# A change to a kernel

A Trainium2 kernel in raw Bass. Each change is traced through the code before it is run; then its result is given, and at the end why.

## The inputs

The reference program's inputs, by name, type and shape:

~~~text
x: float32 [8, 128, 128]
ctx_1024: float32 [8, 120, 128]
L0_attn_Wqkv: float32 [384, 128]
L0_attn_Wg: float32 [16, 128]
L0_attn_bg: float32 [16]
L0_attn_Wb: float32 [16, 128]
L0_attn_bb: float32 [16]
L0_attn_Wout: float32 [128, 128]
L0_xattn_Wq: float32 [128, 128]
L0_xattn_bq: float32 [128]
L0_xattn_Wk: float32 [128, 128]
L0_xattn_bk: float32 [128]
L0_xattn_Wv: float32 [128, 128]
L0_xattn_bv: float32 [128]
L0_xattn_Wo: float32 [128, 128]
L0_xattn_bo: float32 [128]
L0_ffn_W1: float32 [128, 512]
L0_ffn_b1: float32 [512]
L0_ffn_quantum_phases: float32 [512]
L0_ffn_quantum_weights_real: float32 [512]
L0_ffn_quantum_weights_imag: float32 [512]
L0_ffn_W2: float32 [512, 128]
L0_ffn_b2: float32 [128]
L1_attn_W_in: float32 [128, 512]
L1_attn_b_in: float32 [512]
L1_attn_W_x: float32 [256, 32]
L1_attn_b_x: float32 [32]
L1_attn_W_dt: float32 [256, 256]
L1_attn_b_dt: float32 [256]
L1_attn_W_out: float32 [256, 128]
L1_attn_b_out: float32 [128]
L1_attn_A_log: float32 [256, 16]
L1_attn_D_param: float32 [256]
L1_xattn_gamma_media: float32 [128]
L1_xattn_beta_media: float32 [128]
L1_xattn_gamma_lat: float32 [128]
L1_xattn_beta_lat: float32 [128]
L1_xattn_Wq: float32 [128, 1024]
L1_xattn_bq: float32 [1024]
L1_xattn_Wkv: float32 [128, 2048]
L1_xattn_bkv: float32 [2048]
L1_xattn_Wo: float32 [1024, 128]
L1_xattn_bo: float32 [128]
L1_ffn_W_r: float32 [128, 128]
L1_ffn_W_k: float32 [128, 128]
L1_ffn_W_v: float32 [128, 128]
L1_ffn_mu_r: float32 [128]
L1_ffn_mu_k: float32 [128]
~~~

## The kernel

This version passes the check below. Parts that the changes do not touch are left out, as marked.

~~~python
from contextlib import ExitStack
import numpy as np
import concourse.bass as bass
from concourse import mybir
F32 = mybir.dt.float32
BF16 = mybir.dt.bfloat16
ALU = mybir.AluOpType
ACT = mybir.ActivationFunctionType
AX = mybir.AxisListType
P = 128
B, T, D = 8, 128, 128
BT = B * T
HB = B // 2
# ... lines 14 to 17 left out
TC = 120
# ... lines 19 to 22 left out
DI = 256
NH = DI // P
NS = 16
XH = 8
KV = TC + T
EPS = 1e-5
TWO_PI = float(2 * np.pi)
PI_F = float(np.nextafter(np.float32(np.pi), np.float32(0)))
ROUND = 1.5 * 2.0 ** 23
PACKS = {
    "first": [("w_qkvgb", 3 * D + 2 * H), ("gate_bias", 2), ("xT", BT), ("ident", P)],
    "early": [("w_out0", D), ("wq0", D), ("wk0", D), ("wv0", D), ("wo0", D), ("bq0", 1), ("bk0", 1),
              ("bv0", 1), ("mask_k", NK), ("mask_v", D), ("ctxT", B * TC)],
# ... lines 36 to 52 stand in the diff
    "act3_second": ("gated", 2 * NF),
}
# ... lines 55 to 60 left out
def decoder(nc, first, x, early, context, fold, late, rows, out):
    with ExitStack() as ctx:
        sems = {}
        def S(name):
            name = RIDES[name][0] if name in RIDES else name
            if name not in sems:
                sems[name] = ctx.enter_context(nc.semaphore(name))
            return sems[name]
        def after(name, n):
            return S(name), RIDES[name][1] + n
        def sb(name, shape, dt=F32):
            return ctx.enter_context(nc.sbuf_tensor(name, shape, dt))
        where, tiles = {}, {}
# ... lines 74 to 78 left out
        def W(name):
            pack, at, w = where[name]
            return tiles[pack][:, at:at + w]
        row_in = sb("rows_in", [P, len(ROWS), D])
        pick = sb("pick_wide", [3 * 2 * NS, NS, P], BF16)
        ident = W("ident")
        xrow = sb("xrow", [P, 2, B, D])
        xres = sb("xres", [P, B, D])
# ... lines 87 to 89 left out
        kvT = sb("kvT", [P, B, KV])
        kv_ctx = sb("kv_ctx", [P, B, D])
# ... lines 92 to 100 left out
        cstats = sb("cstats", [P, B, 6])
        cmv = sb("cmv", [P, B, 2])
        cveps = sb("cveps", [P, B])
        crstd = sb("crstd", [P, B])
        mhalf = sb("mhalf", [P, B])
        lat_rstd = sb("lat_rstd", [P, B])
        mean_rstd = sb("mean_rstd", [P, B])
        cmean_rstd = sb("cmean_rstd", [P, B])
        table = sb("table", [P, 1])
        neg_a = sb("neg_a", [P, NH, NS])
# ... lines 111 to 120 stand in the diff
        class Arena:
            def __init__(self):
# ... lines 123 to 127 left out
        def bank(k, n=1):
            return ps[:, k * BANK:(k + n) * BANK]
# ... lines 130 to 135 left out
        square = A(2 * T * DH)
# ... lines 137 to 175 left out
        k_ps = bank(0, 2).rearrange("p (t j) -> p t j", j=DH)
# ... lines 177 to 212 left out
        NK4 = NH * NS
        NQ = 2 * NK4
        y_bank = bank(0)
        c_rows = nc.dram_tensor("c_rows_dram", (NS, BT), F32).ap()
        def cols(g):
            return slice(g * HW, (g + 1) * HW)
        def at_step(q):
            return q // NK4, q % NK4 // NS, q % NS
        def chain(q):
            return bank(1 + q % 3)
# ... lines 223 to 228 stand in the diff
                [arena[:, 2 * NH * BT + k * HW:2 * NH * BT + (k + 1) * HW] for k in range(XH)]]
        s5_p = A(2 * 2 * KV).rearrange("p (n h k) -> p n h k", n=2, h=2)
# ... lines 231 to 238 left out
        gate6 = arena[:, 2 * BT + B:3 * BT + B]
        w_now = tiles["early"][:, 0:2 * D].rearrange("p (n c) -> p n c", n=2)
        w_prev = tiles["early"][:, 2 * D:4 * D].rearrange("p (n c) -> p n c", n=2)
        turned6, key6 = (6, 4, 2), (7, 5, 3)
# ... lines 243 to 259 left out
        def substitute_ps(tt, then, i):
            n, left = NC - NP, C - 1 - i
            terms = sub_t[:, 0:n * left * 2 * DH].rearrange("p (c t n) -> p c t n", c=n, t=left)
            then(tt(terms, low[:, own, i + 1:, i:i + 1].to_broadcast([P, n, left, 2 * DH]),
                    X_ps[:, own, i:i + 1].to_broadcast([P, n, left, 2 * DH]), ALU.mult))
            return tt(X_ps[:, own, i + 1:], X_ps[:, own, i + 1:], terms, ALU.subtract)
        block = ctx.enter_context(nc.Block())
        @block.sync
        def _(sp):
# ... lines 269 to 278 stand in the diff
                sp.wait_ge(S("xdbl"), g + 1)
                sp.dma_start(c_rows[:, cols(g)], bc_f[NS:2 * NS, cols(g)]).then_inc(S(f"c_stored{g}"), 16)
                for q in range(g * NK4, (g + 1) * NK4):
                    sp.wait_ge(S(f"c_stored{g}"), 16)
                    if q >= NBUF:
                        sp.wait_ge(S("read_out"), q - NBUF + 1)
                    sp.dma_start(c_wide[:, q % NBUF], c_rows[q % NS, cols(g)].partition_broadcast(P)).then_inc(S(f"c_wide{q % NBUF}"), 16)
            for b, end in PARTS:
                sp.wait_ge(S("normed"), normed(6, end))
                sp.dma_start(out[b:end].rearrange("b t c -> t b c"), xrow[:, 0, b:end]).then_inc(S("stored"), 16)
            sp.wait_ge(S("stored"), len(PARTS) * 16)
        @block.vector
        def _(ve):
            count = [0]
            def step(ins):
                count[0] += 1
                ins.then_inc(S("vector_step"), 1)
            def join():
                ve.wait_ge(S("vector_step"), count[0])
            def then(ins):
                step(ins)
                join()
            tt, stt, ts = nc.vector.tensor_tensor, nc.vector.scalar_tensor_tensor, nc.vector.tensor_scalar
            def add_residual(n, g, acc):
                h = slice(g * HB, (g + 1) * HB)
                if n == 1:
                    ve.wait_ge(S("x_in"), 16)
# ... lines 306 to 309 left out
            def norms(halves):
                last = None
                for n, g, src, dst, make in halves:
# ... lines 313 to 318 left out
                    ts(veps[:, g * HB:(g + 1) * HB], mv[:, g * HB:(g + 1) * HB, 1], EPS, None, ALU.add).then_inc(S("var"), 1)
# ... lines 320 to 324 left out
            def statistics(batches, src):
# ... lines 326 to 330 left out
                join()
            def norm_finish(n, part, batches, src, dst):
                ve.wait_ge(S("rstd"), halves(n, part))
                for b in batches:
                    ts(dst[:, b], src[:, b], mv[:, b, 0:1], rstd[:, b:b + 1],
                       ALU.subtract, ALU.mult).then_inc(S("normed"), 1)
                ve.wait_ge(S("normed"), normed(n, batches[-1] + 1))
# ... lines 338 to 343 stand in the diff
                    ve.wait_ge(S("gates"), 2)
                nc.vector.tensor_reduce(norm2[n], square[:, n * T * DH:(n + 1) * T * DH].rearrange("p (t j) -> p t j", j=DH),
                                        AX.X, ALU.add).then_inc(S("square_sum"), 1)
                ve.wait_ge(S("square_sum"), n + 1)
# ... lines 348 to 353 stand in the diff
                   inv[:, h].unsqueeze(2).to_broadcast([P, T, DH]), ALU.mult).then_inc(S("unit"), 1)
            ve.wait_ge(S("gates"), 2)
            ve.wait_ge(S("v_turned"), 1)
            ve.wait_ge(S("unit"), 2)
            raw = bank(6, 2).rearrange("p (j c t) -> p c t j", j=DH, t=C)
            tt(v_ps[:, own], raw[:, own], beta[:, own].unsqueeze(3).to_broadcast([P, NC - NP, C, DH]),
# ... lines 360 to 362 left out
            ve.wait_ge(*after("k_ps", 1))
# ... lines 364 to 379 left out
            ve.wait_ge(*after("w_ps", 1))
# ... lines 381 to 492 left out
            def fraction(k):
# ... lines 494 to 498 left out
                stt(turns, whole, ROUND, turns, ALU.subtract, ALU.subtract).then_inc(S("fraction"), 1)
            def gate3(k):
                ve.wait_ge(S("sine"), k + 1)
                for m in range(2):
                    f = 2 * (k % 2) + m
                    ang = s3_ang[:, k, m * 512:(m + 1) * 512]
                    stt(ang, ang, s3_cf[:, f:f + 1], bank(s3_banks[k] + m), ALU.mult, ALU.add).then_inc(S("gated"), 1)
            def rectified(k):
                for m in range(2):
                    f = 2 * (k % 2) + m
                    ts(s3_act[1][:, f], s3_ang[:, k, m * 512:(m + 1) * 512], W("b1")[:, f:f + 1], 0.0,
                       ALU.add, ALU.max).then_inc(S("act3_second"), 1)
# ... lines 511 to 519 left out
            gate3(2)
            gate3(3)
# ... lines 522 to 535 stand in the diff
                return tt(bc_r[0:32, cols(g)], bc_f[0:32, cols(g)], bc_parts[0:32, cols(g)], ALU.subtract)
            def b_low(g):
# ... lines 538 to 541 left out
            then(ts(dtu[:, 0, h0], bank(4), 1.0, None, ALU.add))
            stt(dtu[:, 0, h0], dtu[:, 0, h0], 1.0, bank(4), ALU.subtract, ALU.subtract).then_inc(S("dt_lost"), 1)
# ... lines 544 to 552 left out
            tt(dt[:, 0, h0], bank(5), dt[:, 0, h0], ALU.add).then_inc(S("dt"), 1)
            ve.wait_ge(S("dt"), 1)
            then(tt(dtu[:, 0, h0], dt[:, 0, h0], u4[:, 0, h0], ALU.mult))
            def drive_of(q):
                g, n, s = at_step(q)
                ve.wait_ge(S("b_mm"), q + 1)
                if s == 0 and q:
                    ve.wait_ge(S("dtu_ready"), q // NS)
                tt(chain(q), dtu[:, n, cols(g)], chain(q), ALU.mult).then_inc(S("drive"), 1)
            def scan_of(q):
# ... lines 563 to 566 left out
                nc.vector.tensor_tensor_scan(hist[:, q % NBUF], fade[:, q % NFADE], chain(q), 0.0,
                                             ALU.mult, ALU.add).then_inc(S("scan"), 1)
# ... lines 569 to 637 left out
            def add5(b):
# ... lines 639 to 641 left out
                tt(xrow[:, 1, b], out5_bank(b), xres[:, b], ALU.add).then_inc(S("y5_out"), 1)
            def stat5(b):
# ... lines 644 to 646 left out
                for first, last in PARTS:
                    if b == last - 1:
                        ts(veps[:, first:last], mv[:, first:last, 1], EPS, None, ALU.add).then_inc(S("var"), 1)
            def finish5(part):
                norm_finish(5, part, range(*PARTS[part]), xrow[:, 1], xrow[:, 1])
            def gated_residual(part):
                first, last = PARTS[part]
# ... lines 654 to 662 stand in the diff
                ts(veps[:, first:last], mv[:, first:last, 1], EPS, None, ALU.add).then_inc(S("var"), 1)
            def finish6(part):
                norm_finish(6, part, range(*PARTS[part]), xrow[:, 0], xrow[:, 0])
            for k in range(2, NU):
# ... lines 667 to 679 left out
                if k >= 6 and k % 4 == 2:
                    add5(k // 4 - 1)
# ... lines 682 to 697 stand in the diff
            def step(ins):
                count[0] += 1
                ins.then_inc(S("pool_step"), 1)
            def join():
                po.wait_ge(S("pool_step"), count[0])
            def then(ins):
                step(ins)
                join()
            tt, ts = nc.gpsimd.tensor_tensor, nc.gpsimd.tensor_scalar
            nc.gpsimd.memset(low, 0.0).then_inc(S("cleared"), 1)
            nc.gpsimd.memset(att, 0.0).then_inc(S("cleared"), 1)
            nc.gpsimd.memset(mhalf[:], -0.5).then_inc(S("cleared"), 1)
# ... lines 710 to 723 left out
            tt(gcum, decay[:, :, :, 0], alpha[:, :, 0:1].to_broadcast([P, NC, C]), ALU.mult).then_inc(S("decayed"), 1)
            po.wait_ge(S("decayed"), 2)
            then(tt(bgcum, gcum, beta, ALU.mult))
            ts(bgcum, bgcum, -1.0, None, ALU.mult).then_inc(S("decayed"), 1)
            tt(bdecay, decay, beta.unsqueeze(3).to_broadcast([P, NC, C, C]), ALU.mult).then_inc(S("decayed"), 1)
# ... lines 729 to 797 left out
            ts(s3_th, s3_th, PI_F, -PI_F, ALU.min, ALU.max).then_inc(S("theta"), 1)
# ... lines 799 to 801 left out
            ts(s3_bias, s3_bias, 1 / TWO_PI, None, ALU.mult).then_inc(S("theta"), 1)
            po.wait_ge(S("rows_in"), 16)
# ... lines 804 to 813 left out
            ts(s3_cf, s3_cf, 0.1, None, ALU.mult).then_inc(S("gate_factor"), 1)
            power(2, 0)
            residual_half(3, 0, row_in[:, ROWS.index("b2")])
            power(2, 1)
            po.wait_ge(S("projected"), 2 * B + HB)
            residual_half(3, 1, row_in[:, ROWS.index("b2")])
            power(3, 0)
            nc.gpsimd.memset(fade.rearrange("p n (b t) -> p (n b) t", t=T)[:, :, 0:1], 0.0).then_inc(S("fade_zero"), 1)
# ... lines 822 to 831 stand in the diff
                return dt_e[:, m % 2, cols(m // 2)]
            def dt_of(m):
                return dt[:, m % 2, cols(m // 2)]
            def softplus(m, part):
# ... lines 836 to 848 left out
                if part == 4:
                    join()
                    po.wait_ge(S("dt_log"), m + 1)
                    tt(dt_of(m), dt_of(m), dt_l[:, m - 1], ALU.add).then_inc(S("dt"), 1)
# ... lines 853 to 856 left out
            def latent_scale(g):
                h = slice(g * HB, (g + 1) * HB)
                po.wait_ge(S("rstd"), halves(4, g))
                then(tt(lat_rstd[:, h], rstd[:, h], rstd[:, h], ALU.mult))
# ... lines 861 to 876 stand in the diff
                    po.wait_ge(S("turned"), 3 * B + HB * (g + 1))
                    step(tt(kv_lat[:, h], kv_lat[:, h], row_in[:, ROWS.index("g_lat")].unsqueeze(1).to_broadcast([P, HB, D]), ALU.mult))
                else:
                    join()
                    tt(kv_lat[:, h], kv_lat[:, h], row_in[:, ROWS.index("be_lat")].unsqueeze(1).to_broadcast([P, HB, D]),
                       ALU.add).then_inc(S("kv_lat"), 1)
            for q in range(NQ - 1):
# ... lines 884 to 893 left out
                if q == NK4 + 9:
                    po.wait_ge(S("fold_bo_sum"), 1)
                    tt(fold_bo[:], fold_bo[:], row_in[:, ROWS.index("bo1")], ALU.add).then_inc(S("fold_bo"), 1)
                if q == NK4 + 6:
                    power(4, 0)
                    then(ts(mean_rstd[:, 0:HB], mv[:, 0:HB, 0], -1.0, None, ALU.mult))
                    po.wait_ge(S("rstd"), halves(4, 0))
# ... lines 901 to 910 stand in the diff
                    scaled_latents(0, 1)
                if q == NK4 + 20:
                    po.wait_ge(S("fold_bo"), 1)
                    residual_half(5, 0, fold_bo[:])
                if q == NK4 + 22:
                    residual(4, 1, row_in[:, ROWS.index("b_out")])
# ... lines 917 to 921 left out
            ts(omm[:, 0:1], W("mu_k"), -1.0, 1.0, ALU.mult, ALU.add).then_inc(S("one_minus_mu"), 1)
            ts(omm[:, 1:2], W("mu_r"), -1.0, 1.0, ALU.mult, ALU.add).then_inc(S("one_minus_mu"), 1)
            po.wait_ge(S("one_minus_mu"), 2)
            for n, (w, mu) in enumerate((("w_k", "mu_k"), ("w_r", "mu_r"))):
                ts(w_now[:, n], W(w), W(mu), None, ALU.mult).then_inc(S("w_mixed"), 1)
                ts(w_prev[:, n], W(w), omm[:, n:n + 1], None, ALU.mult).then_inc(S("w_mixed"), 1)
            po.wait_ge(S("seen_used"), NQ)
            nc.gpsimd.memset(xpad[:, :, 0:1], 0.0).then_inc(S("xpad"), 1)
            for n, part in ORDER[ORDER.index((5, 0)):]:
                first, last = PARTS[part]
                po.wait_ge(S("var"), halves(n, part))
                tt(rstd[:, first:last], veps[:, first:last], mhalf[:, first:last], ALU.pow).then_inc(S("rstd"), 1)
        @block.scalar
        def _(ac):
            act = nc.scalar.activation
            tables = [0]
            def table_of(function):
                if tables[0]:
                    ac.wait_ge(S("table"), tables[0])
                act(table[:], ident[:, 0:1], function, bias=float(function == ACT.Ln)).then_inc(S("table"), 1)
                tables[0] += 1
            def columns_out(n, g):
                ac.wait_ge(S("turned"), (n - 1) * B + HB * (g + 1))
                act(xcol[:, g * HB:(g + 1) * HB], turned_bank(n, g).rearrange("p (b t) -> p b t", b=HB),
                    ACT.Copy).then_inc(S("xcol"), 1)
            for b in range(0, B, 2):
                ac.wait_ge(S("qkv_mm"), b + 1)
                act(qkvt[:, :, b], bank(b)[:, 0:3 * D + 2 * H].rearrange("p (n h) -> p n h", h=H), ACT.Copy).then_inc(S("qkv_even"), 1)
            ac.wait_ge(S("gates_turned"), 1)
            for n, dst in enumerate((gates[:, 0:T], gates[:, T:])):
                act(dst, bank(4)[:, n * T:(n + 1) * T], ACT.Sigmoid, bias=W("gate_bias")[:, n:n + 1]).then_inc(S("gates"), 1)
            for n in range(2):
                ac.wait_ge(S("kq_turned"), n + 1)
                act(square[:, n * T * DH:(n + 1) * T * DH].rearrange("p (t j) -> p t j", j=DH),
                    bank(2 * n, 2).rearrange("p (j t) -> p t j", j=DH), ACT.Square).then_inc(S("square"), 1)
# ... lines 957 to 962 stand in the diff
            ac.wait_ge(S("beta_v"), 1)
            act(w_ps[:, own], X[:, own, :, DH:], ACT.Copy).then_inc(S("w_ps"), 1)
# ... lines 965 to 970 stand in the diff
            ac.wait_ge(S("k_end"), 1)
            act(kend_ps, Kend.rearrange("p c t j -> p c j t"), ACT.Copy).then_inc(S("kend_ps"), 1)
            ac.wait_ge(S("cleared"), 4)
            at = 0
            for t in range(C):
                k, n = (6, at) if t < C - 1 else (7, 0)
                if t == C - 1:
                    ac.wait_ge(S("solved"), 1)
                    act(U[:, 0], v_ps[:, 0].rearrange("p t i -> p i t"), ACT.Copy).then_inc(S("u_first"), 1)
                    act(X[:, 1:NC - NP, :, 0:DH], v_ps[:, 1:NC - NP], ACT.Copy).then_inc(S("u_first"), 1)
                ac.wait_ge(S("att_mm"), 1 if t < C - 1 else 2)
                act(att[:, :, t, 0:t + 1], bank(k)[:, n:n + NC * (t + 1)].rearrange("p (c i) -> p c i", i=t + 1),
                    ACT.Copy).then_inc(S("att_raw"), 1)
                at += NC * (t + 1)
            def outputs_out(g):
                n = (NR - g) * C
                ac.wait_ge(S("o_mm"), NR * (g + 1) - g)
                act(osb.rearrange("p (i t) -> p i t", i=DH)[:, :, g * NR * C:g * NR * C + n],
                    bank(6 + g)[:, 0:n * DH].rearrange("p (t i) -> p i t", i=DH), ACT.Copy).then_inc(S("osb"), 1)
            for c in range(NC - 1):
                if c == NC - 2:
                    outputs_out(0)
                if c == 1:
                    ac.wait_ge(*after("u_first", 2))
                if c == NC - NP - 1:
                    ac.wait_ge(S("solved_last"), 1)
                    act(w_ps[:, lent], X[:, lent, :, DH:], ACT.Copy).then_inc(S("w_ps"), 1)
                if c:
                    if c >= 3:
                        ac.wait_ge(S("u_ready"), 2 * (c - 2))
                    act(u_terms[:, c % 2, :, :, DH], X[:, c, :, 0:DH].rearrange("p t i -> p i t"), ACT.Copy).then_inc(S("u0_laid"), 1)
# ... lines 1002 to 1043 left out
            def angle(k, blocks=(0, 1)):
                for m in blocks:
                    f = 2 * (k % 2) + m
                    ac.wait_ge(S("hid_mm"), 2 * k + m + 1)
                    act(s3_ang[:, k, m * 512:(m + 1) * 512], bank(s3_banks[k] + m), ACT.Identity,
                        bias=s3_bias[:, f:f + 1], scale=0.1 / TWO_PI).then_inc(S("angle"), 1)
            def rectified(k):
                for m in range(2):
                    f = 2 * (k % 2) + m
                    ac.wait_ge(S("gated"), 2 * k + m + 1)
                    act(s3_act[0][:, f], s3_ang[:, k, m * 512:(m + 1) * 512], ACT.Relu,
                        bias=W("b1")[:, f:f + 1]).then_inc(S("act3"), 1)
# ... lines 1056 to 1097 left out
            def fading(q):
# ... lines 1099 to 1103 left out
                act(fade[:, q % NFADE].rearrange("p (b t) -> p b t", t=T)[:, :, 1:],
                    dt[:, n, cols(g)].rearrange("p (b t) -> p b t", t=T)[:, :, 1:], ACT.Exp,
                    scale=neg_a[:, n, s:s + 1]).then_inc(S("fade"), 1)
# ... lines 1107 to 1122 left out
            def latents_out(g):
                ac.wait_ge(S("turned"), 3 * B + HB * (g + 1))
                act(kvT[:, g * HB:(g + 1) * HB, TC:], bank(6 + g).rearrange("p (b t) -> p b t", b=HB), ACT.Identity,
                    bias=W("be_lat"), scale=W("g_lat")).then_inc(S("kvT_lat"), 1)
            def query_out(g, h):
                ac.wait_ge(S("q5_mm"), g * XH + h + 1)
                act(s5_q[g][h], bank(6 + h % 2), ACT.Identity,
                    bias=fold_bq[:, h:h + 1], scale=float(D) ** -0.5).then_inc(S("q5"), 1)
# ... lines 1131 to 1155 left out
            for q in range(NQ):
# ... lines 1157 to 1161 left out
                if q == 3:
                    for k in range(2):
                        ac.wait_ge(S("fold_vo_mm"), 4 * (k + 1))
                        act(fold_vo[:, 4 * k:4 * k + 4], bank(4 + k).rearrange("p (h c) -> p h c", h=4), ACT.Copy).then_inc(S("fold_vo"), 1)
# ... lines 1166 to 1179 left out
                if q == 19:
                    ac.wait_ge(S("bc_left"), 2)
                    act(bc_parts[32:64, cols(1)], bc_r[0:32, cols(1)], ACT.Copy)
                    act(bc_mid[0:32, cols(1)], bc_r[0:32, cols(1)], ACT.Copy).then_inc(S("bc_mid"), 1)
# ... lines 1184 to 1188 left out
                if q % NK4 == NS + 2:
                    g = q // NK4
                    ac.wait_ge(S("seen_used"), g * NK4 + NS)
                    act(yg[:, 0, cols(g)], y_bank, ACT.Copy).then_inc(S("y0_out"), 1)
                if q == 24:
# ... lines 1194 to 1196 left out
                    gate_in(1, 0, 6)
# ... lines 1198 to 1212 stand in the diff
                        act(xrow[:, 0, b], xrow[:, 0, b], ACT.Identity, bias=mean_rstd[:, b:b + 1],
                            scale=rstd[:, b:b + 1]).then_inc(S("normed"), 1)
                if q == NK4 + 9:
                    ac.wait_ge(S("lat_rstd"), 1)
                    ac.wait_ge(S("normed"), normed(4, HB))
                    for b in range(HB):
                        act(kv_lat[:, b], xrow[:, 0, b], ACT.Copy, scale=lat_rstd[:, b:b + 1]).then_inc(S("normed"), 1)
                if q == NK4 + 11:
# ... lines 1221 to 1231 stand in the diff
                    exponentials(0)
                if q == NK4 + 27:
# ... lines 1234 to 1243 left out
            def columns6_out(part):
                first, last = PARTS[part]
                ac.wait_ge(S("turned"), 4 * B + last)
                act(xpad[:, first:last, 1:], bank(turned6[part])[:, 0:(last - first) * T].rearrange("p (b t) -> p b t", t=T),
                    ACT.Copy).then_inc(S("xpad"), 1)
            def square6(part):
                first, last = PARTS[part]
                kg = kact[:, first * T:last * T]
                ac.wait_ge(S("k6_mm"), part + 1)
# ... lines 1253 to 1262 stand in the diff
                if k <= NU:
                    turned_out(k - 1)
# ... lines 1265 to 1268 left out
                mixed_out(k - 2)
                if 10 <= k < 10 + XH:
# ... lines 1271 to 1285 stand in the diff
            xT = W("xT").rearrange("p (b t) -> p b t", b=B)
            def stay_awake(n, k):
                for _ in range(n):
                    mm(bank(k)[:, 0:256], ident, W("xT")[:, 0:256], start=True, stop=True)
            def turn_half(n, g):
                for b in range(g * HB, (g + 1) * HB):
                    pe.wait_ge(S("normed"), normed(n, b + 1))
                    turn(turned_bank(n, g)[:, b % HB * T:(b % HB + 1) * T], xrow[:, n % 2, b], ident).then_inc(S("turned"), 1)
# ... lines 1294 to 1303 left out
            for n, (k, sem) in ((0, (1, "kq_turned")), (1, (0, "kq_turned")), (3, (2, "v_turned"))):
# ... lines 1305 to 1473 left out
            def output4(g, k, batches):
                pe.wait_ge(S("y_gated"), NH * (g + 1))
# ... lines 1476 to 1480 left out
            def turn_latents(g):
                for b in range(g * HB, (g + 1) * HB):
                    pe.wait_ge(S("normed"), normed(7, b + 1))
                    turn(bank(6, 2)[:, b * T:(b + 1) * T], kv_lat[:, b], ident).then_inc(S("turned"), 1)
            def query(g, h):
# ... lines 1486 to 1488 left out
                mm(bank(6 + h % 2), fold_qk[:, h], kvT[:, g * HB:(g + 1) * HB, TC:], start=True, stop=True).then_inc(S("q5_mm"), 1)
            def similar(u):
# ... lines 1491 to 1493 left out
                if u == 0:
                    pe.wait_ge(S("kvT_ctx"), 2)
# ... lines 1496 to 1500 left out
            def turn_probabilities(u):
# ... lines 1502 to 1504 left out
                for h in range(2):
                    turn(turned5_bank(u)[0:TC, h * T:(h + 1) * T], s5_p[:, u % 2, h, 0:TC], ident)
                    ins = turn(turned5_bank(u)[:, (2 + h) * T:(3 + h) * T], s5_p[:, u % 2, h, TC:], ident)
                ins.then_inc(S("probT5_mm"), 1)
# ... lines 1509 to 1515 stand in the diff
                    pe.wait_ge(S("kv_lat"), b // HB + 1)
                pe.wait_ge(S("probT5"), u + 1)
                mm(mixed5_bank(u), kv_ctx[0:TC, b], s5_pT[0:TC, u % 2, 0:2 * T], start=True, stop=False)
                mm(mixed5_bank(u), kv_lat[:, b], s5_pT[:, u % 2, 2 * T:], start=False, stop=True).then_inc(S("z5_mm"), 1)
            def output5(u):
                b, h = u // 4, 2 * (u % 4)
                pe.wait_ge(S("z5"), u + 1)
                if u == 0:
                    pe.wait_ge(S("y_gated"), 2 * NH)
# ... lines 1525 to 1531 left out
            def turn6(part):
                first, last = PARTS[part]
                for b in range(first, last):
                    pe.wait_ge(S("normed"), normed(5, b + 1))
                    turn(bank(turned6[part])[:, (b - first) * T:(b - first + 1) * T], xrow[:, 1, b], ident).then_inc(S("turned"), 1)
            def mix6(part):
                first, last = PARTS[part]
                pe.wait_ge(*after("w_mixed", 4))
                pe.wait_ge(S("xpad"), part + 2)
                k6 = bank(key6[part])[:, 0:(last - first) * T]
                mm(k6, w_now[:, 0], xpad[:, first:last, 1:], start=True, stop=False)
                mm(k6, w_prev[:, 0], xpad[:, first:last, 0:T], start=False, stop=True).then_inc(S("k6_mm"), 1)
                for b in range(first, last):
                    r6 = bank(turned6[part])[:, (b - first) * D:(b - first + 1) * D]
                    mm(r6, xpad[:, b, 1:], w_now[:, 1], start=True, stop=False)
                    mm(r6, xpad[:, b, 0:T], w_prev[:, 1], start=False, stop=True).then_inc(S("r6_mm"), 1)
            def out6(part):
                first, last = PARTS[part]
# ... lines 1550 to 1563 left out
            for q in range(NQ):
# ... lines 1565 to 1586 left out
                if q == 12:
                    pe.wait_ge(S("u_in"), 2 * NH)
# ... lines 1589 to 1603 left out
                if q == 20:
                    pe.wait_ge(S("dt_relu"), 3)
                    project4(NH + 1, 0, 6, "z_mm")
                if q == 21:
                    pe.wait_ge(S("bc_high"), 2)
                    project4(NH, 1, 7, "z_mm")
# ... lines 1610 to 1617 stand in the diff
                        last = mm(bank(5)[:, D:2 * D], W("bv1")[:, h:h + 1].to_broadcast([P, P]), fo[:, h],
# ... lines 1619 to 1624 stand in the diff
                    stay_awake(1, 7)
                if q == NK4 + 10:
# ... lines 1627 to 1637 stand in the diff
                    similar(0)
                if q == NK4 + 25:
# ... lines 1640 to 1648 left out
            for k in range(2, NU + 3):
# ... lines 1650 to 1660 left out
                    turn_latents(1)
                if 9 <= k < 9 + XH:
# ... lines 1663 to 1671 stand in the diff
            mix6(1)
            turn6(2)
            out6(1)
            mix6(2)
            out6(2)
_INS = ["first", "x", "early", "context", "fold", "late", "rows"]
def layout(i):
    i = {k: np.asarray(v) for k, v in i.items()}
    def col(v):
        return v.reshape(-1, P).T
# ... lines 1682 to 1691 left out
    v = {
# ... lines 1693 to 1703 left out
        "wo1": blocks(i["L1_xattn_Wo"]), "bq1": col(i["L1_xattn_bq"]), "bv1": col(i["L1_xattn_bkv"][XH * D:]),
        "w1": i["L0_ffn_W1"], "b1": col(i["L0_ffn_b1"]), "theta": col(i["L0_ffn_quantum_phases"]),
        "w_re": col(i["L0_ffn_quantum_weights_real"]), "w_im": col(i["L0_ffn_quantum_weights_imag"]),
        "w2": blocks(i["L0_ffn_W2"]),
        "w_in": i["L1_attn_W_in"], "b_in": col(i["L1_attn_b_in"]), "w_x": blocks(i["L1_attn_W_x"]),
        "w_dt": blocks(i["L1_attn_W_dt"]), "b_dt": col(i["L1_attn_b_dt"]), "w_out": blocks(i["L1_attn_W_out"]),
# ... lines 1710 to 1715 stand in the diff
    }
    packs = {p: np.ascontiguousarray(np.concatenate([v[n] for n, _ in cols], 1)) for p, cols in PACKS.items()}
# ... lines 1718 to 1724 stand in the diff
    import concourse.bacc as bacc
# ... lines 1726 to 1737 left out
~~~

## The check

Each version is built for the chip and then run in the instruction-level simulator with its race detector on. The run must end, and the outputs must be finite and agree with the reference within bounds. A version can fail by a data race, a semaphore race, a deadlock, NaN or inf, wrong values, a read of memory that it has not written, or a refusal by the build. The simulator fills memory that was never written with NaN and refuses most reads of bytes that still belong to an earlier tile.

## Change 1, to the kernel above

~~~diff
--- before.py
+++ after.py
@@ -36,17 +36,19 @@
     "fold": [("wq1T", XH * D), ("wk1T", XH * D), ("wv1T", XH * D), ("wo1", XH * D), ("bq1", XH), ("bv1", XH)],
     "late": [("w1", FF), ("b1", NF), ("theta", NF), ("w_re", NF), ("w_im", NF), ("w2", NF * D), ("w_in", 2 * DI),
              ("b_in", 2 * NH), ("w_x", NH * 2 * NS), ("w_dt", NH * DI), ("b_dt", NH), ("w_out", NH * D),
-             ("a_log", NH * NS), ("d_skip", NH), ("b_x", 1), ("g_lat", 1), ("be_lat", 1),
+             ("a_log", NH * NS), ("d_skip", NH), ("b_x", 1), ("g_lat", 1), ("be_lat", 1), ("g_med", 1), ("be_med", 1),
              ("w_r", D), ("w_k", D), ("w_v", D), ("mu_r", 1), ("mu_k", 1),
              ("pick", 2 * NS)],
 }
-ROWS = ["bo0", "b2", "b_out", "bo1", "g_med", "be_med", "g_lat", "be_lat"]
+ROWS = ["bo0", "b2", "b_out", "bo1", "g_lat", "be_lat"]
 RIDES = {
-    "k_ps": ("square", 2),
+    "ctx_root": ("square", 2),
+    "k_ps": ("square", 3),
+    "ctx_back": ("v_turned", 1),
     "kend_ps": ("norm_root", 2),
     "u_first": ("gates", 2),
     "w_ps": ("qkv_even", B // 2),
-    "mean_rstd": ("ctx_rstd", 1),
+    "mean_rstd": ("gate_factor", 1),
     "inverse5": ("ctx_var", 1),
     "bc_mid": ("theta_sin", 1),
     "w_mixed": ("one_minus_mu", 2),
@@ -111,10 +113,12 @@
         arena = sb("arena", [P, 27000])
         ps = ctx.enter_context(nc.psum_tensor("ps", [P, 8 * BANK], F32))
         PARTS = [(0, HB), (HB, B - 1), (B - 1, B)]
-        ORDER = [(1, 0), (1, 1), (2, 0), (2, 1), (3, 0), (3, 1), (4, 0), (4, 1), (5, 0), (5, 1), (5, 2), (6, 0), (6, 1), (6, 2)]
+        ORDER = [(1, 0), (1, 1), (2, 0), (2, 1), (3, 0), (3, 1), (4, 0), (4, 1), (5, 0), (6, 0), (5, 1), (5, 2), (6, 1), (6, 2)]
         def normed(n, k=B):
             if n in (4, 7):
                 return 3 * B + k + (HB if n == 7 else 0) + (HB if k > HB else 0)
+            if n == 5 and k > HB or n == 6 and k <= HB:
+                return 5 * B + HB + k
             return {1: 0, 2: B, 3: 2 * B, 5: 5 * B, 6: 6 * B}[n] + k
         def halves(n, g):
             return ORDER.index((n, g)) + 1
@@ -223,6 +227,7 @@
         def c_ready(q):
             return S(f"c_wide{q % NBUF}"), 16 * (q // NBUF + 1)
         NU = 4 * B
+        CTX_BANKS = (4, 6)
         folded = [tiles["fold"][:, k * HW:(k + 1) * HW] for k in range(4)]
         lower = [arena[:, late_q + k * HW:late_q + (k + 1) * HW] for k in range(4)]
         s5_q = [folded + lower,
@@ -269,10 +274,10 @@
             soon = 3 * D + 2 * H + 2 + BT // 2
             sp.dma_start(tiles["first"][:, 0:soon], first[:, 0:soon]).then_inc(S("first_in"), 16)
             sp.dma_start(tiles["first"][:, soon:], first[:, soon:]).then_inc(S("second_in"), 16)
-            sp.dma_start(xres[:], x).then_inc(S("x_in"), 16)
-            sp.dma_start(tiles["early"][:], early).then_inc(S("early_in"), 16)
             sp.dma_start(kv_ctx[0:TC], context).then_inc(S("ctx_in"), 16)
             sp.dma_start(tiles["fold"][:], fold).then_inc(S("fold_in"), 16)
+            sp.dma_start(tiles["early"][:], early).then_inc(S("early_in"), 16)
+            sp.dma_start(xres[:], x).then_inc(S("x_in"), 16)
             sp.dma_start(row_in[:], rows.partition_broadcast(P)).then_inc(S("rows_in"), 16)
             sp.dma_start(tiles["late"][:], late).then_inc(S("late_in"), 16)
             for g in range(2):
@@ -338,6 +343,17 @@
             for b in range(1, B, 2):
                 ve.wait_ge(S("qkv_mm"), b + 1)
                 nc.vector.tensor_copy(qkvt[:, :, b], bank(b)[:, 0:3 * D + 2 * H].rearrange("p (n h) -> p n h", h=H)).then_inc(S("qkv_odd"), 1)
+                if b == B - 3:
+                    ve.wait_ge(S("ctx_in"), 16)
+                    for i in range(2):
+                        step(nc.vector.bn_stats(cstats[0:TC, i], kv_ctx[0:TC, i]))
+            for b in range(2, B):
+                step(nc.vector.bn_stats(cstats[0:TC, b], kv_ctx[0:TC, b]))
+            join()
+            for b in range(B):
+                step(nc.vector.bn_aggr(cmv[0:TC, b], cstats[0:TC, b]))
+            join()
+            ts(cveps[0:TC], cmv[0:TC, :, 1], EPS, None, ALU.add).then_inc(S("ctx_var"), 1)
             for n in range(2):
                 ve.wait_ge(S("square"), n + 1)
                 if n:
@@ -348,6 +364,10 @@
                 ts(norm2[n], norm2[n], 1e-24, None, ALU.max).then_inc(S("floored"), 1)
             for n, dst in ((0, K), (1, Q)):
                 h = slice(n * T, (n + 1) * T)
+                if n:
+                    ve.wait_ge(*after("ctx_root", 1))
+                    then(nc.vector.reciprocal(crstd[0:TC], crstd[0:TC]))
+                    stt(cmean_rstd[0:TC], cmv[0:TC, :, 0], -1.0, crstd[0:TC], ALU.mult, ALU.mult).then_inc(S("ctx_rstd"), 1)
                 ve.wait_ge(S("norm_root"), n + 1)
                 then(nc.vector.reciprocal(inv[:, h], norm2[n]))
                 tt(dst, bank(2 * n, 2).rearrange("p (j t) -> p t j", j=DH),
@@ -522,14 +542,6 @@
             ve.wait_ge(S("gated"), 2 * NF)
             rectified(2)
             rectified(3)
-            ve.wait_ge(S("ctx_in"), 16)
-            for b in range(B):
-                step(nc.vector.bn_stats(cstats[0:TC, b], kv_ctx[0:TC, b]))
-            join()
-            for b in range(B):
-                step(nc.vector.bn_aggr(cmv[0:TC, b], cstats[0:TC, b]))
-            join()
-            ts(cveps[0:TC], cmv[0:TC, :, 1], EPS, None, ALU.add).then_inc(S("ctx_var"), 1)
             def b_left(g):
                 ve.wait_ge(S("xdbl"), g + 1)
                 ve.wait_ge(S("bc_high"), g + 1)
@@ -654,9 +666,9 @@
                 h = slice(first * T, last * T)
                 ve.wait_ge(S("recept"), part + 1)
                 ve.wait_ge(S("kv_mm"), last)
-                then(tt(gate6[:, h], gate6[:, h], bank(key6[part])[:, 0:(last - first) * T], ALU.mult))
-                then(tt(xrow[:, 0, first:last], xrow[:, 1, first:last],
-                        gate6[:, h].rearrange("p (b c) -> p b c", c=D), ALU.add))
+                then(stt(gate6[:, h], gate6[:, h], 1.0, bank(key6[part])[:, 0:(last - first) * T], ALU.add, ALU.mult))
+                then(stt(xrow[:, 0, first:last], gate6[:, h].rearrange("p (b c) -> p b c", c=D), 0.5,
+                         xrow[:, 1, first:last], ALU.mult, ALU.add))
             def variances6(part):
                 first, last = PARTS[part]
                 statistics(range(first, last), xrow[:, 0])
@@ -682,16 +694,22 @@
                     stat5(k // 4 - 1)
                 if k == 20:
                     finish5(0)
+                if k == 27:
+                    gated_residual(0)
+                if k == 28:
+                    variances6(0)
+                if k == 29:
+                    finish6(0)
             finish5(1)
             add5(B - 1)
             stat5(B - 1)
             finish5(2)
-            for part in range(len(PARTS)):
-                gated_residual(part)
-                variances6(part)
-                if part:
-                    finish6(part - 1)
-            finish6(part)
+            gated_residual(1)
+            gated_residual(2)
+            variances6(1)
+            variances6(2)
+            finish6(1)
+            finish6(2)
         @block.gpsimd
         def _(po):
             count = [0]
@@ -822,10 +840,6 @@
             for n in range(NH):
                 ts(diag_d[:, n], ident, W("d_skip")[:, n:n + 1], None, ALU.mult).then_inc(S("diag_d"), 1)
             residual_half(4, 0, row_in[:, ROWS.index("b_out")])
-            po.wait_ge(S("ctx_var"), 1)
-            then(tt(crstd[0:TC], cveps[0:TC], mhalf[0:TC], ALU.pow))
-            then(ts(cmean_rstd[0:TC], cmv[0:TC, :, 0], -1.0, None, ALU.mult))
-            tt(cmean_rstd[0:TC], cmean_rstd[0:TC], crstd[0:TC], ALU.mult).then_inc(S("ctx_rstd"), 1)
             def kept_of(m):
                 return dtu[:, m % 2, cols(m // 2)]
             def exp_of(m):
@@ -861,16 +875,6 @@
                 then(tt(lat_rstd[:, h], lat_rstd[:, h], mv[:, h, 1], ALU.mult))
                 then(ts(lat_rstd[:, h], lat_rstd[:, h], EPS, None, ALU.add))
                 tt(lat_rstd[:, h], lat_rstd[:, h], mhalf[:, h], ALU.pow).then_inc(S("lat_rstd"), 1)
-            def media(part):
-                if part == 0:
-                    po.wait_ge(S("ctx_norm"), B)
-                    po.wait_ge(S("rows_in"), 16)
-                    step(tt(kv_ctx[0:TC], kv_ctx[0:TC],
-                            row_in[0:TC, ROWS.index("g_med")].unsqueeze(1).to_broadcast([TC, B, D]), ALU.mult))
-                else:
-                    join()
-                    tt(kv_ctx[0:TC], kv_ctx[0:TC], row_in[0:TC, ROWS.index("be_med")].unsqueeze(1).to_broadcast([TC, B, D]),
-                       ALU.add).then_inc(S("kv_ctx"), 1)
             def scaled_latents(g, part):
                 h = slice(g * HB, (g + 1) * HB)
                 if part == 0:
@@ -901,10 +905,6 @@
                     tt(mean_rstd[:, 0:HB], mean_rstd[:, 0:HB], rstd[:, 0:HB], ALU.mult).then_inc(S("mean_rstd"), 1)
                 if q == NK4 + 7:
                     latent_scale(0)
-                if q == NK4 + 11:
-                    media(0)
-                if q == NK4 + 13:
-                    media(1)
                 if q == NK4 + 16:
                     scaled_latents(0, 0)
                 if q == NK4 + 18:
@@ -957,6 +957,9 @@
             for n in range(2):
                 ac.wait_ge(S("floored"), n + 1)
                 act(norm2[n], norm2[n], ACT.Sqrt).then_inc(S("norm_root"), 1)
+                if n == 0:
+                    ac.wait_ge(S("ctx_var"), 1)
+                    act(crstd[0:TC], cveps[0:TC], ACT.Sqrt).then_inc(S("ctx_root"), 1)
             ac.wait_ge(S("unit"), 2)
             act(k_ps, K, ACT.Copy).then_inc(S("k_ps"), 1)
             ac.wait_ge(S("w_start"), 1)
@@ -965,6 +968,10 @@
             for g in range(2):
                 ac.wait_ge(S("fold_qk_mm"), 4 * (g + 1))
                 act(fold_qk[:, 4 * g:4 * g + 4], bank(6 + g).rearrange("p (h c) -> p h c", h=4), ACT.Copy).then_inc(S("fold_qk"), 1)
+            ac.wait_ge(S("ctx_rstd"), 1)
+            for b in range(B):
+                act(kv_ctx[0:TC, b], kv_ctx[0:TC, b], ACT.Identity, bias=cmean_rstd[0:TC, b:b + 1],
+                    scale=crstd[0:TC, b:b + 1]).then_inc(S("ctx_norm"), 1)
             ac.wait_ge(S("late_in"), 16)
             act(pick[:], W("pick")[0:96, 0:NS].unsqueeze(2).to_broadcast([96, NS, P]), ACT.Copy).then_inc(S("pick"), 1)
             ac.wait_ge(S("low_ready"), 1)
@@ -1198,15 +1205,20 @@
                     gate_in(0, 1, 7)
                     gate_in(1, 1, 4)
                     table_of(ACT.Exp)
+                if q in (29, 30):
+                    k = q - 29
+                    ac.wait_ge(S("ctxT5_mm"), HB * (k + 1))
+                    act(kvT[:, k * HB:(k + 1) * HB, 0:TC], bank(CTX_BANKS[k]).rearrange("p (b t) -> p b t", b=HB)[:, :, 0:TC],
+                        ACT.Identity, bias=W("be_med"), scale=W("g_med")).then_inc(S("kvT_ctx"), 1)
+                if q in (32, 33):
+                    k = q - 32
+                    ac.wait_ge(*after("ctx_back", HB * (k + 1)))
+                    act(kv_ctx[0:TC, k * HB:(k + 1) * HB], bank(CTX_BANKS[k])[0:TC].rearrange("p (b c) -> p b c", b=HB),
+                        ACT.Copy).then_inc(S("kv_ctx"), 1)
                 if q == NK4 + 3:
                     ac.wait_ge(S("fold_bo_mm"), 1)
                     act(fold_bq[:], bank(5)[:, 0:XH], ACT.Copy, scale=float(D) ** -0.5).then_inc(S("fold_bq"), 1)
                     act(fold_bo[:], bank(5)[:, D:2 * D], ACT.Copy).then_inc(S("fold_bo_sum"), 1)
-                if q in (NK4 + 4, NK4 + 5):
-                    ac.wait_ge(S("ctx_rstd"), 1)
-                    for b in range((q - NK4 - 4) * HB, (q - NK4 - 3) * HB):
-                        act(kv_ctx[0:TC, b], kv_ctx[0:TC, b], ACT.Identity, bias=cmean_rstd[0:TC, b:b + 1],
-                            scale=crstd[0:TC, b:b + 1]).then_inc(S("ctx_norm"), 1)
                 if q == NK4 + 8:
                     ac.wait_ge(*after("mean_rstd", 1))
                     for b in range(HB):
@@ -1221,11 +1233,6 @@
                     latents_out(0)
                 if NK4 + 13 <= q < NK4 + 19:
                     query_out(0, q - NK4 - 13)
-                if q in (NK4 + 19, NK4 + 20):
-                    k = q - NK4 - 19
-                    ac.wait_ge(S("ctxT5_mm"), HB * (k + 1))
-                    act(kvT[:, k * HB:(k + 1) * HB, 0:TC], bank(4 + k).rearrange("p (b t) -> p b t", b=HB)[:, :, 0:TC],
-                        ACT.Copy).then_inc(S("kvT_ctx"), 1)
                 if q in (NK4 + 21, NK4 + 22):
                     query_out(0, q - NK4 - 15)
                 if q == NK4 + 25:
@@ -1253,10 +1260,11 @@
                 act(kg, bank(key6[part])[:, 0:(last - first) * T], ACT.Relu).then_inc(S("k_relu"), 1)
                 ac.wait_ge(S("k_relu"), part + 1)
                 act(kg, kg, ACT.Square).then_inc(S("k_act"), 1)
-            def sigmoid6(part):
+            def tanh6(part):
                 first, last = PARTS[part]
                 ac.wait_ge(S("r6_mm"), last)
-                act(gate6[:, first * T:last * T], bank(turned6[part])[:, 0:(last - first) * T], ACT.Sigmoid).then_inc(S("recept"), 1)
+                act(gate6[:, first * T:last * T], bank(turned6[part])[:, 0:(last - first) * T], ACT.Tanh,
+                    scale=0.5).then_inc(S("recept"), 1)
             for k in range(2, NU + 2):
                 if k == 9:
                     latents_out(1)
@@ -1271,15 +1279,15 @@
                     query_out(1, k - 10)
                 if k == 22:
                     columns6_out(0)
-                if k == 26:
+                if k == 24:
                     square6(0)
-            table_of(ACT.Sigmoid)
-            sigmoid6(0)
+                if k == 25:
+                    tanh6(0)
             square6(1)
             columns6_out(2)
-            sigmoid6(1)
+            tanh6(1)
             square6(2)
-            sigmoid6(2)
+            tanh6(2)
         @block.tensor
         def _(pe):
             mm, turn = nc.tensor.matmul, nc.tensor.transpose
@@ -1509,7 +1517,7 @@
             def mix_context(u):
                 b = u // 4
                 if u == 0:
-                    pe.wait_ge(S("kv_ctx"), 1)
+                    pe.wait_ge(S("kv_ctx"), 2)
                 else:
                     pe.wait_ge(S("z5"), u)
                 if u % (4 * HB) == 0:
@@ -1610,8 +1618,20 @@
                 if q == 23:
                     pe.wait_ge(S("dt_relu"), 4)
                     project4(NH + 1, 1, 4, "z_mm")
-                if q == NK4 - 1:
+                if q == 28:
                     pe.wait_ge(S("gz"), 4)
+                    pe.wait_ge(S("ctx_norm"), B)
+                if q in (28, 29):
+                    k = q - 28
+                    for i in range(HB):
+                        turn(bank(CTX_BANKS[k])[:, i * T:i * T + TC], kv_ctx[0:TC, k * HB + i],
+                             ident[0:TC, 0:TC]).then_inc(S("ctxT5_mm"), 1)
+                if q in (31, 32):
+                    k = q - 31
+                    pe.wait_ge(S("kvT_ctx"), k + 1)
+                    for i in range(HB):
+                        turn(bank(CTX_BANKS[k])[0:TC, i * D:(i + 1) * D], kvT[:, k * HB + i, 0:TC],
+                             ident).then_inc(S("ctx_back"), 1)
                 if NK4 - 1 <= q < NK4 + 3:
                     for h in range(2 * (q - NK4 + 1), 2 * (q - NK4 + 2)):
                         mm(bank(5)[:, h:h + 1], fk[:, h], W("bq1")[:, h:h + 1], start=(h == 0), stop=False)
@@ -1619,6 +1639,8 @@
                                   start=False, stop=(h == XH - 1))
                     if h == XH - 1:
                         last.then_inc(S("fold_bo_mm"), 1)
+                if q == NK4 + 3:
+                    pe.wait_ge(S("kv_ctx"), 2)
                 if q in (NK4 + 3, NK4 + 4):
                     output4(0, 4, range(2 * (q - NK4 - 3), 2 * (q - NK4 - 3) + 2))
                 if NK4 + 5 <= q < NK4 + 10:
@@ -1627,11 +1649,6 @@
                     turn_latents(0)
                 if NK4 + 12 <= q < NK4 + 18:
                     query(0, q - NK4 - 12)
-                if q in (NK4 + 18, NK4 + 19):
-                    k = q - NK4 - 18
-                    pe.wait_ge(S("kv_ctx"), 1)
-                    for b in range(k * HB, (k + 1) * HB):
-                        turn(bank(4, 2)[:, b * T:b * T + TC], kv_ctx[0:TC, b], ident[0:TC, 0:TC]).then_inc(S("ctxT5_mm"), 1)
                 if q in (NK4 + 20, NK4 + 21):
                     query(0, q - NK4 - 14)
                 if q == NK4 + 23:
@@ -1663,9 +1680,9 @@
                     query(1, k - 9)
                 if k == 21:
                     turn6(0)
+                if k == 23:
+                    mix6(0)
                 if k == 25:
-                    mix6(0)
-                if k == 28:
                     out6(0)
                 if k == NU:
                     turn6(1)
@@ -1710,6 +1727,7 @@
         "a_log": blocks(i["L1_attn_A_log"]), "d_skip": col(i["L1_attn_D_param"]),
         "b_x": tall(i["L1_attn_b_x"][:, None]),
         "g_lat": col(i["L1_xattn_gamma_lat"]), "be_lat": col(i["L1_xattn_beta_lat"]),
+        "g_med": col(i["L1_xattn_gamma_media"]), "be_med": col(i["L1_xattn_beta_media"]),
         "w_r": i["L1_ffn_W_r"].T, "w_k": i["L1_ffn_W_k"].T, "w_v": i["L1_ffn_W_v"].T,
         "mu_r": col(i["L1_ffn_mu_r"]), "mu_k": col(i["L1_ffn_mu_k"]),
         "pick": tall(np.tile(np.eye(2 * NS, dtype=np.float32), (3, 1))),
@@ -1718,7 +1736,6 @@
     packs["x"] = i["x"].transpose(1, 0, 2)
     packs["context"] = i["ctx_1024"].transpose(1, 0, 2)
     packs["rows"] = np.stack([i["L0_xattn_bo"], i["L0_ffn_b2"], i["L1_attn_b_out"], i["L1_xattn_bo"],
-                              i["L1_xattn_gamma_media"], i["L1_xattn_beta_media"],
                               i["L1_xattn_gamma_lat"], i["L1_xattn_beta_lat"]])
     return packs
 def kernel(**inputs):
~~~

### Trace

1. Diff in order.
- `PACKS["late"]` gains `g_med`, `be_med`; `ROWS` drops from 8 to 6.
- `RIDES`: new `ctx_root` (on `square`, 2) and `ctx_back` (on `v_turned`, 1); `k_ps` moves to (`square`, 3); `mean_rstd` moves to (`gate_factor`, 1).
- `ORDER` puts (6,0) after (5,0); `normed` is remapped.
- `CTX_BANKS = (4, 6)`; SP load order changes.
- Vector: context stats and `crstd`/`cmean_rstd` move to the start; `gated_residual` uses two `stt`; part 0 of stage 6 moves to k=27..29.
- Pool: context rstd and `media` removed.
- Scalar: context Sqrt and `kv_ctx` copies are added, normalisation and `kvT` copies move; Sigmoid becomes Tanh; `square6(0)`, `tanh6(0)` move to k=24, 25.
- PE: context transposes at q=28, 29, back at 31, 32; `mix6(0)`, `out6(0)` at k=23, 25.
- `layout`: two columns added, two rows dropped.

2. Host data. `ROWS` is now bo0, b2, b_out, bo1, g_lat, be_lat, and the stack lists the same six in order. `col` of a 128-vector gives [128,1], matching width 1. SBUF changes by +8 bytes and -1024 bytes. The only printed readers of the two dropped rows were in `media`, which is removed. Each load has its own semaphore, so the new load order changes no meaning.

3. Does the shared `square` count stay unambiguous? Scalar issues Square twice (1, 2), then Sqrt for n=0, then `ctx_root` (3), then Sqrt for n=1, then `k_ps` (4). `after("ctx_root", 1)` is 3 and `after("k_ps", 1)` is 4. All come from Scalar, whose queue the Trainium skill's PSUM page calls strict FIFO. Values 1 to 4 each have one meaning.

4. Is there a cycle in the early context chain? Vector posts `ctx_var` before its first `square` wait. Scalar's `ctx_var` wait follows `floored` 1, which Vector posts later still. Vector waits for `square` 3 only in the n=1 trip of the `unit` loop, after both `floored` posts. `crstd` is written by Sqrt, inverted under `then`, and read by `stt` after the join. `(mean * -1) * crstd` is the old formula. `bn_stats` writes batches 0, 1 at b=5 and 2..7 afterwards; a join covers all eight before `bn_aggr`, and a second join precedes `cveps`. No cycle, and every byte is written first.

5. Removed Pool code took `po.wait_ge(S("ctx_var"), 1)` with it, which also ordered Pool behind Vector's `rectified(3)`. Does a later Pool write need that? Printed later work such as `softplus` consumes `dt_log` and layer-4 values, which descend from the `act3` outputs. Some of its buffer waits are left out; nothing printed is exposed. The `mhalf` memset still serves the other powers.

6. `mean_rstd` now rides `gate_factor`. The printed increment is one, by Pool, on `s3_cf`; the later `mean_rstd` increment is Pool's too and gives 2, as `after("mean_rstd", 1)` asks. Lines 804 to 813 are left out and could hold another increment; none is shown. Leaving it on `ctx_rstd` would have mixed Vector and Pool increments, and the move avoids this.

7. Context banks. At q=28 PE waits `gz` 4 and `ctx_norm` 8.
- The last users of banks 6 and 4 were `project4(NH+1,0,6)` at 20 and `project4(NH+1,1,4)` at 23, read by `gate_in(1,0,6)` and `gate_in(1,1,4)`; `gz` 4 is the wait the passing code used before reusing bank 5.
- Scalar at 29, 30 waits `ctxT5_mm` 4, 8 and writes `kvT` with `g_med` and `be_med`; `late_in` was waited for long before, on the same engine.
- PE at 31, 32 waits `kvT_ctx` 1, 2 and transposes back over the bank just read.
- Scalar at 32, 33 waits `v_turned` 1+4=5, then 9, and writes `kv_ctx`; its earlier `ctxT5_mm` 8 shows that PE has finished reading the old bytes.
- `output4(0, 4, ...)` at NK4+3 reuses bank 4 after `kv_ctx` 2. Bank 6 waits until `turn_latents(0)` at NK4+10, later on the same PE queue. The fold work at 31..34 is in bank 5; chains are banks 1 to 3 and `y_bank` is 0.
No overlap shows.

8. Shapes: [120,128] with a 120×120 identity gives [128,120]; back with the full identity gives [120,128]. Per-partition scale is right once D is on partitions. The value is normalised × gamma + beta on both paths. `mix_context` waits `kv_ctx` 2 and `similar(0)` waits `kvT_ctx` 2.

9. Deadlock across q. Scalar 29 needs PE 28, PE 31 needs Scalar 29, Scalar 32 needs PE 31, PE NK4+3 needs Scalar 33. Every edge goes back at least one trip. PE 28 needs the fourth `gz`, issued by a Scalar trip above the inserted q=29 code. The look-ahead of the matmuls is left out; no printed line closes a cycle.

10. Counts of stage 5 and 6. Halves: (5,0)=9, (6,0)=10, (5,1)=11, (5,2)=12, (6,1)=13, (6,2)=14. Vector posts `var` for (5,0) before k=20, (6,0) at k=28. (5,1) belongs to `stat5(6)`; `add5(6)` is at k=30, so it comes later. The sequence matches `ORDER`. `normed`: finish5(0) takes 41..44; (6,k≤4) gives 45..48; (5,5..7) 49..51; (5,8) 52; (6,5..8) 53..56. SP waits 48, 55, 56. All agree with issue order.

11. Part 0 in the loop: `finish5(0)` Vector 20, `turn6(0)` PE 21, `columns6_out(0)` Scalar 22, `mix6(0)` PE 23, `square6(0)` Scalar 24, `tanh6(0)` Scalar 25, `out6(0)` PE 25, `gated_residual(0)` Vector 27. The chain runs forward. Its banks are 6 and 7, whose last `query(1, ...)` is k=16; `xpad` requires the copies done. `veps`, `mv`, `rstd` of batches 0..3 were consumed before `finish5(0)` ended with its `normed` wait.

12. `gate6` is columns 2056 to 3080 of the arena and is now written during the attention loop. Does a loop buffer live there? `s5_q[1]` spans 4096 to 8192. The write follows `r6_mm`, which follows `xpad`, whose memset waits `seen_used` NQ, so scan readers are done. The placement of `s5_p` and other allocator buffers is left out; no overlap is shown.

13. Arithmetic: `(tanh(r/2) + 1) * kv`, then times 0.5 plus `xrow[:, 1]`, equals sigmoid gating. The first `stt` has one PSUM input, which Vector may take per the Trainium skill's PSUM page. After the loop, parts 1 and 2 wait only on Scalar and PE, which wait on `finish5(1)` and `finish5(2)`, already issued.

14. Forecast: no fault follows from the printed lines. The riskiest new access is the transpose into banks 4 and 6 at q=28 and 29, closed by `pe.wait_ge(S("gz"), 4)` before and `pe.wait_ge(S("kv_ctx"), 2)` after. Residual doubt lies in the hidden arena placement and `gate_factor` lines. A pass is expected.

Verdict before the run: it passes the check (chance of passing: 80 in 100).

### Result

The version passed the check. It also gave the right result on a Trainium2 chip.

## Why change 1 passed

A near version failed with a data race:

~~~text
PsumBankConflict: PSUM bank conflict (core 0): PE WRITE(ps) and the earlier Activation READ(ps) both use PSUM bank 4, partitions 0-31, and nothing orders them: the earlier instruction is Activation instruction #181 and engine PE is only synchronized with Activation instructions through #180.
Prior Instruction I-2542 : ACT Activation wait:S[v_turned]>=5 out=[dt.float32@kv_ctx_set:[[1024, 120], [1, 512]]] in=[dt.float32@ps_set+2048:[[4096, 120], [1, 512]], 0, 1, 0] func=ActivationFunctionType.Copy  update:S[kv_ctx]++1
[cut]
~~~

From that version to this one:

~~~diff
--- before.py
+++ after.py
@@ -1640,4 +1640,6 @@
                     if h == XH - 1:
                         last.then_inc(S("fold_bo_mm"), 1)
+                if q == NK4 + 3:
+                    pe.wait_ge(S("kv_ctx"), 2)
                 if q in (NK4 + 3, NK4 + 4):
                     output4(0, 4, range(2 * (q - NK4 - 3), 2 * (q - NK4 - 3) + 2))
~~~

The tightest place is bank 4. `CTX_BANKS = (4, 6)` makes it hold the context batches transposed back. At q = 32 Scalar copies them out under `after("ctx_back", HB * (k + 1))`, which is `v_turned` 5, and increments `kv_ctx`. At q = NK4 + 3 = 35 PE runs `output4(0, 4, ...)` into the same bank. The passing version first executes `pe.wait_ge(S("kv_ctx"), 2)`, so both copies out of banks 4 and 6 have ended.

The near version lacks only that wait. Its message names the Activation copy waiting `S[v_turned]>=5`, reading `ps_set+2048` (4 × 512, bank 4) and updating `kv_ctx`. That copy is Activation #181, and PE was ordered only through #180. The PE instruction is cut off; it is likely the first matmul of `output4`, whose printed `y_gated` wait evidently did not cover the copy. The message says that nothing orders the two accesses.

The deciding rule comes from the message and from the Trainium skill's PSUM page: two engines on one bank and quadrant must be ordered by a semaphore. The same wait also precedes `turn_latents(0)`, the next printed use of bank 6, on the PE queue.

The trace in hindsight. Step 7 decided it: it traced the copies at q = 32 and 33 and closed bank 4 with `kv_ctx` 2, the very wait that the near version lacks; step 14 named it again. One clause is false, without effect on the verdict: step 13 says that after the loop parts 1 and 2 "wait only on Scalar and PE", but `finish6` also waits for `rstd`, which Pool posts in its last loop. Step 11 is thin: "`xpad` requires the copies done" protects `mix6`, while `turn6(0)` writes bank 6 before the `xpad` copy, and the lines that order it after `query_out` are left out. Steps 5, 6, 9 and 12 rested on left-out lines (Pool buffer waits, `gate_factor`, the look-ahead of the matmuls, arena placement). The pass found no fault in any of these in the simulator, and the chip run was also right.

To carry over. When a change parks a new short-lived result in a PSUM bank, find the next instruction that writes that bank and check that its engine waits for the copy that empties it, not merely for its own inputs.
